# A change to a kernel

A Trainium2 kernel in Tile for eight cores. Each change is traced through the code before it is run; then its result is given, and at the end why.

## The inputs

From the reference program:

~~~python
kernel_name = 'mk_seq_postln_d1_jaxref_r8_398a40'
~~~

The reference program's inputs, by name, type and shape, before any split over the cores:

~~~text
L0_attn_x: bfloat16 [2, 1024, 128]
L0_attn_wq: bfloat16 [128, 128]
L0_attn_wk: bfloat16 [128, 128]
L0_attn_wv: bfloat16 [128, 128]
L0_attn_wgq: bfloat16 [128, 64]
L0_attn_wgk: bfloat16 [128, 64]
L0_attn_wgv: bfloat16 [128, 64]
L0_attn_r_out_w: bfloat16 [64, 128]
L0_attn_gate_local_w: bfloat16 [16, 8]
L0_attn_gate_remote_w: bfloat16 [16, 8]
L0_attn_w_out: bfloat16 [128, 128]
L0_ffn_w1_w: bfloat16 [512, 128]
L0_ffn_w1_s: bfloat16 [512]
L0_ffn_w2_w: bfloat16 [512, 128]
L0_ffn_w2_s: bfloat16 [512]
L0_ffn_h1_w: bfloat16 [512, 512]
L0_ffn_h1_s: bfloat16 [512]
L0_ffn_h2_w: bfloat16 [512, 512]
L0_ffn_h2_s: bfloat16 [512]
L0_ffn_w3_w: bfloat16 [128, 512]
L0_ffn_w3_s: bfloat16 [128]
~~~

## The kernel

This version passes the check below.

~~~python
import numpy as np
import ml_dtypes
from concourse import bass, mybir
from concourse.replica_groups import get_cc_xor_peer_info
BF = mybir.dt.bfloat16
F32 = mybir.dt.float32
ACT = mybir.ActivationFunctionType
OP = mybir.AluOpType
NEG = -1.0e30
EPS = 1e-5
SC = 1.0 / float(np.sqrt(8.0))
def input_shard_spec():
    return {"L0_attn_x": ("core_a", None, None)}
def _tables():
    p = np.arange(128)
    a = {}
    a["ident"] = np.eye(128, dtype=np.float32)
    key = (p % 32)[:, None]
    q = np.arange(32)[None, :]
    prev = np.where(key > q, 0.0, NEG)
    own = np.where(key <= q, 0.0, NEG)
    pat = np.concatenate([prev, own], 1)
    first = np.concatenate([np.full_like(prev, NEG), own], 1)
    a["mask"] = np.concatenate([first, pat], 1)
    a["hm"] = (((p // 8) % 4)[:, None] == np.arange(4)[None, :]).astype(np.float32)
    lat = np.zeros((16, 4, 128), np.float32)
    for c in range(4):
        for g in range(16):
            lat[g, c, :] = np.where((p % 64) > 16 * c + g, NEG, 0.0)
    a["lat"] = lat.reshape(16, 512)
    qg = np.zeros((16, 256), np.float32)
    for g in range(16):
        qg[g, 16 * g : 16 * g + 16] = 1.0
    a["qg"] = qg
    d = np.arange(128)
    a["vm"] = (((d // 8) % 4)[None, :] == (p // 32)[:, None]).astype(np.float32)
    a["bd"] = ((d // 8)[None, :] == (p // 8)[:, None]).astype(np.float32)
    d64 = np.arange(64)
    gv = np.zeros((128, 4, 64), np.float32)
    for hp in range(4):
        gv[:, hp, :] = (d64 // 8)[None, :] == (2 * hp + p // 64)[:, None]
    a["gv"] = gv.reshape(128, 256)
    def pack(names):
        off, o, cols = {}, 0, []
        for n in names:
            w = a[n].shape[1]
            off[n] = (o, w)
            o += w
            cols.append(a[n])
        return np.ascontiguousarray(np.concatenate(cols, 1)).astype(ml_dtypes.bfloat16), off
    return pack(["ident", "mask", "hm"]), pack(["vm", "bd", "gv"]), pack(["qg", "lat"])
def kernel(tc, ins, outs):
    nc = tc.nc
    out = outs[0]
    ET = mybir.EngineType
    i_ = {k.replace("L0_attn_", "").replace("L0_ffn_", ""): v[tuple([slice(None)] * len(v.shape))] for k, v in ins.items()}
    x = i_["x"]
    (ca_np, ca_off), (cb_np, cb_off), (cl_np, cl_off) = _tables()
    ca_dram = nc.inline_tensor(ca_np, name="const_a")
    cb_dram = nc.inline_tensor(cb_np, name="const_b")
    cl_dram = nc.inline_tensor(cl_np, name="const_l")
    WL = cl_np.shape[1]
    WA, WB = ca_np.shape[1], cb_np.shape[1]
    with tc.manual_schedule(), tc.sbuf_pool(name="sb", bufs=1) as sb, tc.psum_pool(name="ps", bufs=1) as ps:
        def T(name, shape, dt=BF):
            return sb.tile(shape, dt, name=name)
        bank = [ps.tile([128, 512], F32, name=f"bank{k}") for k in range(8)]
        every = T("every", [128, 7, 256])
        xall = T("xall", [128, 1056])
        xT = T("xT", [128, 288])
        cl = T("cl", [128, WL])
        ca = T("ca", [128, WA])
        cb = T("cb", [128, WB])
        wq, wk, wv = (T(n, [128, 128]) for n in ("wq", "wk", "wv"))
        wgq, wgk, wgv = (T(n, [128, 64]) for n in ("wgq", "wgk", "wgv"))
        r_out = T("r_out", [64, 128])
        w_out = T("w_out", [128, 128])
        gcol = T("gcol", [128, 2, 1])
        w1T, w2T = (T(n, [128, 1, 512]) for n in ("w1T", "w2T"))
        h1T, h2T = (T(n, [128, 4, 512]) for n in ("h1T", "h2T"))
        w3T = T("w3T", [128, 4, 128])
        s_bf = T("s_bf", [128, 4, 4])
        s3 = T("s3", [128, 128])
        warm = T("warm", [128, 512])
        Vm = T("Vm", [128, 9, 128])
        half = T("half", [128, 2], F32)
        tiny = T("tiny", [128, 1], F32)
        nc.sync.dma_start_transpose(out=xall[:, 32:1056].rearrange("p (o t) -> p o t", o=1), in_=x[0])
        nc.scalar.dma_start(out=ca[:], in_=ca_dram[:, :])
        nc.gpsimd.dma_start(out=wk[:], in_=i_["wk"])
        nc.scalar.dma_start(out=wq[:], in_=i_["wq"])
        nc.gpsimd.dma_start(out=wgq[:], in_=i_["wgq"])
        nc.scalar.dma_start(out=cb[:], in_=cb_dram[:, :])
        nc.gpsimd.dma_start(out=wgk[:], in_=i_["wgk"])
        nc.sync.dma_start(out=wv[:], in_=i_["wv"])
        nc.gpsimd.dma_start(out=wgv[:], in_=i_["wgv"])
        nc.vector.memset(warm[:], 0.0)
        nc.vector.memset(cl[:], 0.0)
        nc.sync.dma_start(out=cl[0:16, :], in_=cl_dram[:, :])
        with nc.allow_non_contiguous_dma(reason="per-partition scalars"):
            for k, n in enumerate(["gate_local_w", "gate_remote_w"]):
                nc.gpsimd.dma_start(out=gcol[:, k, :], in_=i_[n].rearrange("h (d o) -> (h d) o", o=1))
        nc.scalar.preload_act_table_set("natural_log_exp_and_others")
        nc.sync.dma_start_transpose(out=w1T[:], in_=i_["w1_w"])
        nc.sync.dma_start_transpose(out=w2T[:], in_=i_["w2_w"])
        nc.sync.dma_start_transpose(out=h1T[:], in_=i_["h1_w"])
        nc.sync.dma_start_transpose(out=h2T[:], in_=i_["h2_w"])
        nc.sync.dma_start_transpose(out=w3T[:], in_=i_["w3_w"])
        def A(n):
            o, w = ca_off[n]
            return ca[:, o : o + w]
        def B(n):
            o, w = cb_off[n]
            return cb[:, o : o + w]
        ident = A("ident")
        vmask = B("vm")
        gvmask = B("gv").rearrange("p (h d) -> p h d", d=64)
        def mm(o, lhsT, rhs, start=False, stop=True, **kw):
            nc.tensor.matmul(o, lhsT=lhsT, rhs=rhs, start=start, stop=stop, skip_group_check=True, **kw)
        def spin(b, n, w=512):
            for _ in range(n):
                mm(bank[b][:, 512 - w : 512], warm[:, 0:128], warm[:, 0:w], start=True)
        c_dve = nc.vector.partition_id() % 4
        nc.vector.memset(xall[:, 0:32], 0.0)
        nc.vector.memset(Vm[:], 0.0)
        nc.vector.memset(half[:], -0.5)
        hm = T("hm", [128, 4], F32)
        mask0 = T("mask0", [128, 64])
        lat = T("lat", [128, 128])
        gcf = T("gcf", [128, 2], F32)
        wgb = T("wgb", [128, 2, 128])
        s_f = T("s_f", [128, 4, 4], F32)
        w3s = T("w3s", [128, 4, 128])
        nc.gpsimd.tensor_copy(out=gcf[:], in_=gcol[:, :, 0])
        for k in range(2):
            nc.gpsimd.tensor_scalar(out=wgb[:, k, :], in0=B("bd"), scalar1=gcf[:, k : k + 1], scalar2=None, op0=OP.mult)
        nc.gpsimd.dma_start(out=r_out[:], in_=i_["r_out_w"])
        nc.gpsimd.dma_start(out=w_out[:], in_=i_["w_out"])
        with nc.allow_non_contiguous_dma(reason="per-partition scales"):
            for k, n in enumerate(["w1_s", "w2_s", "h1_s", "h2_s"]):
                nc.gpsimd.dma_start(out=s_bf[:, k, :], in_=i_[n].rearrange("(c p) -> p c", p=128))
        nc.gpsimd.dma_start(out=s3[:], in_=i_["w3_s"].rearrange("(o d) -> o d", o=1).to_broadcast([128, 128]))
        nc.gpsimd.tensor_copy(out=s_f[:], in_=s_bf[:])
        for k in range(4):
            nc.gpsimd.tensor_tensor(out=w3s[:, k, :], in0=w3T[:, k, :], in1=s3[:], op=OP.mult)
        nc.vector.tensor_copy(out=xT[:], in_=xall[:, bass.ds(c_dve * 256, 288)])
        nc.vector.tensor_copy(out=hm[:], in_=A("hm"))
        o0, _ = ca_off["mask"]
        nc.vector.tensor_copy(out=mask0[:], in_=ca[:, bass.ds((c_dve + 3) // 4 * 64 + o0, 64)])
        xo = xT[:, 32:288]
        spin(7, 6)
        Qp, Kp = bank[5], bank[4]
        mm(Qp[:, 0:256], wq[:], xo, start=True)
        mm(Kp[:, 0:288], wk[:], xT[:], start=True)
        mm(Qp[0:64, 256:512], wgq[:], xo)
        S = bank[0:4]
        for r in range(4):
            mm(
                S[r][:, 64:512].rearrange("p (b w) -> p b w", w=64), ident,
                A("mask")[:, 64:128].unsqueeze(1).to_broadcast([128, 7, 64]), start=True, stop=False,
            )
            mm(S[r][:, 0:64], ident, mask0[:], stop=False)
        Km = T("Km", [128, 9, 4, 32])
        qT = T("qT", [128, 256])
        gqT = T("gqT", [64, 256])
        kv = Kp[:, 0:288].rearrange("p (b w) -> p b w", w=32)
        nc.vector.tensor_copy(out=qT[:], in_=Qp[:, 0:256])
        for h in range(2):
            nc.scalar.activation(out=Km[:, :, h, :], in_=kv, func=ACT.Copy, scale=hm[:, h : h + 1])
        for h in range(2, 4):
            nc.vector.tensor_scalar(out=Km[:, :, h, :], in0=kv, scalar1=hm[:, h : h + 1], scalar2=None, op0=OP.mult)
        nc.scalar.activation(out=gqT[:], in_=Qp[0:64, 256:512], func=ACT.Copy)
        PG = bank[6]
        xp = xall[:, 32:1056].rearrange("p (n j) -> p j n", j=16)
        for n in range(16):
            mm(PG[:, 0:64], ident, xp[:, n, :], start=(n == 0), stop=(n == 15))
        pooled = T("pooled", [128, 2, 64])
        nc.vector.tensor_scalar(out=pooled[:], in0=PG[:, 0:64].unsqueeze(1).to_broadcast([128, 2, 64]), scalar1=1.0 / 16.0, scalar2=None, op0=OP.mult)
        nc.vector.tensor_copy(out=lat[:], in_=cl[:, bass.ds(c_dve * 128 + cl_off["lat"][0], 128)])
        mm(PG[0:64, 64:128], wgk[:], pooled[:, 0, :], start=True)
        mm(PG[:, 128:192], pooled[:].rearrange("p a n -> p (a n)"), wgv[:])
        gkm = T("gkm", [64, 4, 64])
        nc.vector.tensor_tensor(
            out=gkm[:], in0=PG[0:64, 64:128].unsqueeze(1).to_broadcast([64, 4, 64]),
            in1=hm[0:64, :].unsqueeze(2).to_broadcast([64, 4, 64]), op=OP.mult,
        )
        gvm = T("gvm", [128, 4, 64])
        nc.vector.tensor_tensor(
            out=gvm[:], in0=PG[:, 128:192].unsqueeze(1).to_broadcast([128, 4, 64]), in1=gvmask, op=OP.mult,
        )
        for r in range(4):
            for kb in range(-1, 8):
                lo = max(0, 64 * kb + 32)
                hi = min(512, 64 * kb + 96)
                q0, q1 = max(0, 32 * kb), min(256, 32 * kb + 64)
                mm(S[r][:, lo:hi], Km[32 * r : 32 * r + 32, kb + 1, :, :], qT[32 * r : 32 * r + 32, q0:q1])
        Vp = PG[:, 192:480]
        wvv = wv[:].rearrange("p (r h d) -> p r h d", r=4, h=4)
        for kb in range(9):
            for h in range(4):
                mm(
                    Vp[32 * h : 32 * h + 32, 32 * kb : 32 * kb + 32].rearrange("p (r d) -> p r d", d=8),
                    xT[:, 32 * kb : 32 * kb + 32], wvv[:, :, h, :], tile_position=(0, 32 * h),
                )
        for h in range(4):
            p0 = 32 * h
            nc.vector.tensor_copy(
                out=Vm[p0 : p0 + 32].rearrange("p k (r c) -> p (k r) c", c=32)[:, :, 8 * h : 8 * h + 8],
                in_=Vp[p0 : p0 + 32].rearrange("p (k d) -> p k d", d=8),
            )
        Zp = bank[7]
        for k in range(2):
            mm(Zp[:, 256 * k : 256 * k + 256], wgb[:, k, :], qT[:], start=(k == 0))
        Sr = bank[4:6]
        for g in range(2):
            for pp in range(2):
                mm(Sr[g][:, 256 * pp : 256 * pp + 256], lat[:], cl[:, 0:256], start=(pp == 0), stop=False)
        for hp in range(4):
            g, pp = hp // 2, hp % 2
            mm(Sr[g][:, 256 * pp : 256 * pp + 256], gkm[32 * g : 32 * g + 32, 2 * pp : 2 * pp + 2, :], gqT[32 * g : 32 * g + 32, :])
        ez = T("ez", [128, 512], F32)
        PT = [T(f"PT{r}", [128, 512]) for r in range(4)]
        PR = [T(f"PR{g}", [128, 2, 256]) for g in range(2)]
        for r in range(4):
            if r == 2:
                nc.scalar.activation(out=ez[:], in_=Zp[:], func=ACT.Exp, scale=-1.0)
            nc.scalar.activation(out=PT[r][:], in_=S[r][:], func=ACT.Exp, scale=SC)
        for g in range(2):
            nc.scalar.activation(out=PR[g][:].rearrange("p a q -> p (a q)"), in_=Sr[g][:], func=ACT.Exp, scale=SC)
        nc.vector.tensor_scalar(out=ez[:], in0=ez[:], scalar1=1.0e18, scalar2=1.0, op0=OP.min, op1=OP.add)
        nc.vector.memset(every[:], 0.0)
        onesbd = vmask[:, 0:32]
        OD = bank[6]
        for r in range(4):
            P = PT[r]
            o = OD[32 * r : 32 * r + 32, 0:256]
            dn = OD[32 * r : 32 * r + 32, 256:512]
            for kb in (0, 2, 4, 6, -1, 1, 3, 5, 7):
                lo = max(0, 64 * kb + 32)
                hi = min(512, 64 * kb + 96)
                q0, q1 = max(0, 32 * kb), min(256, 32 * kb + 64)
                mm(o[:, q0:q1], Vm[:, kb + 1, 32 * r : 32 * r + 32], P[:, lo:hi], start=(kb == 0), stop=(kb % 2 != 0), tile_position=(0, 32 * r))
            Pv = P[:].rearrange("p (b w) -> p b w", w=64)
            dv = dn.rearrange("p (b w) -> p b w", w=32)
            mm(dv, onesbd, Pv[:, :, 32:64], stop=False, tile_position=(0, 32 * r))
            mm(dv, onesbd, Pv[:, :, 0:32], tile_position=(0, 32 * r))
            if r < 3:
                spin(r, 1)
        RD = bank[7]
        for hp in range(4):
            mm(RD[0:64, 256:512], gvmask[:, hp, :], PR[hp // 2][:, hp % 2, :], start=(hp == 0), stop=(hp == 3))
        for hp in range(4):
            mm(RD[0:64, 0:256], gvm[:, hp, :], PR[hp // 2][:, hp % 2, :], stop=(hp == 3))
        sig = T("sig", [128, 512], F32)
        nc.scalar.activation(out=sig[:], in_=ez[:], func=ACT.Ln)
        ld = T("ld", [128, 256], F32)
        lr = T("lr", [64, 256], F32)
        nc.scalar.activation(out=lr[:], in_=RD[0:64, 256:512], func=ACT.Ln)
        nc.scalar.activation(out=lr[:], in_=lr[:], func=ACT.Exp, scale=-1.0)
        nc.scalar.activation(out=sig[:], in_=sig[:], func=ACT.Exp, scale=-1.0)
        nc.scalar.activation(out=ld[:], in_=OD[:, 256:512], func=ACT.Ln)
        nc.scalar.activation(out=ld[:], in_=ld[:], func=ACT.Exp, scale=-1.0)
        rem = T("rem", [64, 256])
        nc.vector.tensor_tensor(out=rem[:], in0=lr[:], in1=RD[0:64, 0:256], op=OP.mult)
        og = T("og", [128, 256], F32)
        nc.vector.tensor_tensor(out=og[:], in0=sig[:, 0:256], in1=OD[:, 0:256], op=OP.mult)
        spin(0, 5)
        Rp = bank[4][:, 0:256]
        mm(Rp, r_out[:], rem[:], start=True)
        re_ = T("re_", [128, 256])
        nc.vector.tensor_tensor(out=re_[:], in0=sig[:, 256:512], in1=Rp, op=OP.mult)
        lo_ = T("lo_", [128, 256])
        nc.vector.tensor_tensor(out=lo_[:], in0=og[:], in1=ld[:], op=OP.mult)
        xq = xo.rearrange("p (q t) -> p t q", t=2)
        lov = lo_[:].rearrange("p (q t) -> p t q", t=2)
        rev = re_[:].rearrange("p (q t) -> p t q", t=2)
        Yp = bank[5]
        for t in range(2):
            mm(Yp[:, 128 * t : 128 * t + 128], xq[:, t, :], ident, start=(t == 0), stop=False)
        for t in range(2):
            mm(Yp[:, 128 * t : 128 * t + 128], rev[:, t, :], w_out[:], stop=False)
        for t in range(2):
            mm(Yp[:, 128 * t : 128 * t + 128], lov[:, t, :], w_out[:])
        def layernorm(src, nm, dt):
            st = T("st" + nm, [128, 2, 6], F32)
            mv = T("mv" + nm, [128, 2, 2], F32)
            ve = T("ve" + nm, [128, 2], F32)
            rs = T("rs" + nm, [128, 2], F32)
            ys = T("ys" + nm, [128, 2, 128], dt)
            for t in range(2):
                nc.vector.bn_stats(out=st[:, t, :], in_=src[:, 128 * t : 128 * t + 128])
            for t in range(2):
                nc.vector.bn_aggr(out=mv[:, t, :], in_=st[:, t, :])
            nc.vector.tensor_scalar(out=ve[:], in0=mv[:, :, 1], scalar1=EPS, scalar2=None, op0=OP.add)
            nc.gpsimd.tensor_tensor(out=rs[:], in0=ve[:], in1=half[:], op=OP.pow)
            for t in range(2):
                nc.vector.tensor_scalar(
                    out=ys[:, t, :], in0=src[:, 128 * t : 128 * t + 128],
                    scalar1=mv[:, t, 0:1], scalar2=None, op0=OP.subtract,
                )
            return ys, rs
        nc.scalar.preload_act_table_set("silu_and_others")
        spin(0, 8)
        ysa, rsa = layernorm(Yp, "a", BF)
        dg = T("dg", [128, 2, 128])
        for t in range(2):
            nc.vector.tensor_scalar(out=dg[:, t, :], in0=ident, scalar1=rsa[:, t : t + 1], scalar2=None, op0=OP.mult)
        Xp = bank[4][:, 256:512]
        for t in range(2):
            mm(Xp[:, 128 * t : 128 * t + 128], ysa[:, t, :], dg[:, t, :], start=(t == 0))
        x1T = T("x1T", [128, 256])
        nc.vector.tensor_copy(out=x1T[:], in_=Xp)
        with tc.collective(replica_groups=[list(range(8))], shared_outs=[every[:]], sems=1) as cc:
            (recv,) = cc.sems
            hA = [T(f"hA{c}", [128, 256]) for c in range(4)]
            for c in range(4):
                U = bank[c]
                mm(U[:, 0:256], w1T[:, 0, 128 * c : 128 * c + 128], x1T[:], start=True)
                mm(U[:, 256:512], w2T[:, 0, 128 * c : 128 * c + 128], x1T[:])
                sg = T(f"sg{c}", [128, 256], F32)
                nc.scalar.activation(out=sg[:], in_=U[:, 0:256], func=ACT.Silu, scale=s_f[:, 0, c : c + 1])
                nc.vector.scalar_tensor_tensor(out=hA[c][:], in0=U[:, 256:512], scalar=s_f[:, 1, c : c + 1], in1=sg[:], op0=OP.mult, op1=OP.mult)
            def dense_gelu(src, wT, k, nm, banks):
                dst = [T(f"{nm}{c}", [128, 256]) for c in range(4)]
                for j in range(4):
                    for c in range(4):
                        if j < 2 or c == 0:
                            mm(bank[banks + c][:, 0:256], wT[:, j, 128 * c : 128 * c + 128], src[j][:], start=(j == 0), stop=(j == 3))
                for c in range(1, 4):
                    for j in range(2, 4):
                        mm(bank[banks + c][:, 0:256], wT[:, j, 128 * c : 128 * c + 128], src[j][:], start=(j == 0), stop=(j == 3))
                for c in range(4):
                    nc.scalar.activation(out=dst[c][:], in_=bank[banks + c][:, 0:256], func=ACT.Gelu, scale=s_f[:, k, c : c + 1])
                return dst
            nc.scalar.preload_act_table_set("gelu_and_others")
            hB = dense_gelu(hA, h1T, 2, "hB", 4)
            hC = dense_gelu(hB, h2T, 3, "hC", 0)
            Fp = bank[4]
            for t in range(2):
                mm(Fp[:, 128 * t : 128 * t + 128], x1T[:, 128 * t : 128 * t + 128], ident, start=(t == 0), stop=False)
            for j in range(4):
                for t in range(2):
                    mm(Fp[:, 128 * t : 128 * t + 128], hC[j][:, 128 * t : 128 * t + 128], w3s[:, j, :], stop=(j == 3))
            ysb, rsb = layernorm(Fp, "b", F32)
            mine = T("mine", [128, 2, 128])
            for t in range(2):
                nc.vector.tensor_scalar(out=mine[:, t, :], in0=ysb[:, t, :], scalar1=rsb[:, t : t + 1], scalar2=None, op0=OP.mult)
            m2 = mine[:].rearrange("p t d -> p (t d)")
            for arm in tc.SwitchCoreId([ET.Pool]):
                r = arm.logical % 8
                if r:
                    to = get_cc_xor_peer_info(arm.logical, r, node_id_4=arm.node_id_4)
                    cc.remote_dma(every[:, r - 1, :], m2, remote_sem=recv, pid=to.peer_pid, routing_id=to.peer_routing_id, dma_engine_mask=to.peer_dma_mask)
                else:
                    cc.wait_entry_barrier(synchronizes=[])
                    n = sum(get_cc_xor_peer_info(arm.logical + k, k, node_id_4=arm.node_id_4).peer_dma_mask.bit_count() for k in range(1, 8))
                    cc.wait_inc(recv, n, acquire=[every[:]])
        ov = out[:, :, :].rearrange("b (s p t) d -> p (b s) (t d)", p=128, t=2)
        nc.scalar.dma_start(out=ov[:, 0, :], in_=m2)
        nc.sync.dma_start(out=ov[:, 1:8, :], in_=every[:])
~~~

## The check

Each version is built for the chip and then run in the instruction-level simulator with its race detector on. The run must end, and the outputs must be finite and agree with the reference within bounds. A version can fail by a data race, a semaphore race, a deadlock, NaN or inf, wrong values, a read of memory that it has not written, or a refusal by the build. The simulator fills memory that was never written with NaN and refuses most reads of bytes that still belong to an earlier tile. Tile gives a tile its slot at its first write; tiles of one tag take their slots in the order in which the code first writes them, while other ready work may be reordered; a deadlock over slots is found when the kernel is built.

## Change 1, to the kernel above

~~~diff
--- before.py
+++ after.py
@@ -131,9 +131,11 @@
         wgb = T("wgb", [128, 2, 128])
         s_f = T("s_f", [128, 4, 4], F32)
         w3s = T("w3s", [128, 4, 128])
+        gcat = T("gcat", [128, 4, 128])
         nc.gpsimd.tensor_copy(out=gcf[:], in_=gcol[:, :, 0])
         for k in range(2):
             nc.gpsimd.tensor_scalar(out=wgb[:, k, :], in0=B("bd"), scalar1=gcf[:, k : k + 1], scalar2=None, op0=OP.mult)
+        nc.gpsimd.tensor_copy(out=gcat[:, :, 64:128], in_=gvmask)
         nc.gpsimd.dma_start(out=r_out[:], in_=i_["r_out_w"])
         nc.gpsimd.dma_start(out=w_out[:], in_=i_["w_out"])
         with nc.allow_non_contiguous_dma(reason="per-partition scales"):
@@ -148,34 +150,70 @@
         o0, _ = ca_off["mask"]
         nc.vector.tensor_copy(out=mask0[:], in_=ca[:, bass.ds((c_dve + 3) // 4 * 64 + o0, 64)])
         xo = xT[:, 32:288]
-        spin(7, 6)
-        Qp, Kp = bank[5], bank[4]
-        mm(Qp[:, 0:256], wq[:], xo, start=True)
-        mm(Kp[:, 0:288], wk[:], xT[:], start=True)
-        mm(Qp[0:64, 256:512], wgq[:], xo)
+        spin(7, 7)
+        Qp, Kp, GQp = bank[5], bank[4], bank[7]
         S = bank[0:4]
-        for r in range(4):
+        def mask_init(r):
             mm(
                 S[r][:, 64:512].rearrange("p (b w) -> p b w", w=64), ident,
                 A("mask")[:, 64:128].unsqueeze(1).to_broadcast([128, 7, 64]), start=True, stop=False,
             )
             mm(S[r][:, 0:64], ident, mask0[:], stop=False)
+        def score(r):
+            for kb in range(-1, 8):
+                lo = max(0, 64 * kb + 32)
+                hi = min(512, 64 * kb + 96)
+                q0, q1 = max(0, 32 * kb), min(256, 32 * kb + 64)
+                mm(S[r][:, lo:hi], Km[32 * r : 32 * r + 32, kb + 1, :, :], qT[32 * r : 32 * r + 32, q0:q1])
+        mm(Kp[:, 0:288], wk[:], xT[:], start=True)
+        mm(Qp[:, 0:256], wq[:], xo, start=True)
+        mask_init(0)
+        mask_init(1)
         Km = T("Km", [128, 9, 4, 32])
         qT = T("qT", [128, 256])
         gqT = T("gqT", [64, 256])
         kv = Kp[:, 0:288].rearrange("p (b w) -> p b w", w=32)
+        km = []
+        for h in range(2):
+            km.append(nc.scalar.activation(out=Km[:, :, h, :], in_=kv, func=ACT.Copy, scale=hm[:, h : h + 1]))
+        for h in range(2, 4):
+            k = nc.vector.tensor_scalar(out=Km[:, :, h, :], in0=kv, scalar1=hm[:, h : h + 1], scalar2=None, op0=OP.mult)
+            for o in km[:2]:
+                tc.declare_no_dep(k.ins, o.ins, reason="disjoint head columns of Km")
         nc.vector.tensor_copy(out=qT[:], in_=Qp[:, 0:256])
-        for h in range(2):
-            nc.scalar.activation(out=Km[:, :, h, :], in_=kv, func=ACT.Copy, scale=hm[:, h : h + 1])
-        for h in range(2, 4):
-            nc.vector.tensor_scalar(out=Km[:, :, h, :], in0=kv, scalar1=hm[:, h : h + 1], scalar2=None, op0=OP.mult)
-        nc.scalar.activation(out=gqT[:], in_=Qp[0:64, 256:512], func=ACT.Copy)
         PG = bank[6]
+        Vp = PG[:, 192:480]
+        wvv = wv[:].rearrange("p (r h d) -> p r h d", r=4, h=4)
+        for kb in range(9):
+            for h in range(4):
+                mm(
+                    Vp[32 * h : 32 * h + 32, 32 * kb : 32 * kb + 32].rearrange("p (r d) -> p r d", d=8),
+                    xT[:, 32 * kb : 32 * kb + 32], wvv[:, :, h, :], start=True, tile_position=(0, 32 * h),
+                )
+        for h in range(4):
+            p0 = 32 * h
+            dst = Vm[p0 : p0 + 32].rearrange("p k (r c) -> p (k r) c", c=32)[:, :, 8 * h : 8 * h + 8]
+            src = Vp[p0 : p0 + 32].rearrange("p (k d) -> p k d", d=8)
+            if h < 2:
+                nc.scalar.activation(out=dst, in_=src, func=ACT.Copy)
+            else:
+                nc.vector.tensor_copy(out=dst, in_=src)
+        PT = [T(f"PT{r}", [128, 512]) for r in range(4)]
+        PR = [T(f"PR{g}", [128, 2, 256]) for g in range(2)]
+        ez = T("ez", [128, 512], F32)
+        score(0)
+        mask_init(2)
+        score(1)
+        mask_init(3)
+        score(2)
+        score(3)
+        mm(GQp[0:64, 0:256], wgq[:], xo, start=True)
         xp = xall[:, 32:1056].rearrange("p (n j) -> p j n", j=16)
         for n in range(16):
             mm(PG[:, 0:64], ident, xp[:, n, :], start=(n == 0), stop=(n == 15))
         pooled = T("pooled", [128, 2, 64])
         nc.vector.tensor_scalar(out=pooled[:], in0=PG[:, 0:64].unsqueeze(1).to_broadcast([128, 2, 64]), scalar1=1.0 / 16.0, scalar2=None, op0=OP.mult)
+        nc.vector.tensor_copy(out=gqT[:], in_=GQp[0:64, 0:256])
         nc.vector.tensor_copy(out=lat[:], in_=cl[:, bass.ds(c_dve * 128 + cl_off["lat"][0], 128)])
         mm(PG[0:64, 64:128], wgk[:], pooled[:, 0, :], start=True)
         mm(PG[:, 128:192], pooled[:].rearrange("p a n -> p (a n)"), wgv[:])
@@ -184,33 +222,16 @@
             out=gkm[:], in0=PG[0:64, 64:128].unsqueeze(1).to_broadcast([64, 4, 64]),
             in1=hm[0:64, :].unsqueeze(2).to_broadcast([64, 4, 64]), op=OP.mult,
         )
-        gvm = T("gvm", [128, 4, 64])
         nc.vector.tensor_tensor(
-            out=gvm[:], in0=PG[:, 128:192].unsqueeze(1).to_broadcast([128, 4, 64]), in1=gvmask, op=OP.mult,
+            out=gcat[:, :, 0:64], in0=PG[:, 128:192].unsqueeze(1).to_broadcast([128, 4, 64]), in1=gvmask, op=OP.mult,
         )
-        for r in range(4):
-            for kb in range(-1, 8):
-                lo = max(0, 64 * kb + 32)
-                hi = min(512, 64 * kb + 96)
-                q0, q1 = max(0, 32 * kb), min(256, 32 * kb + 64)
-                mm(S[r][:, lo:hi], Km[32 * r : 32 * r + 32, kb + 1, :, :], qT[32 * r : 32 * r + 32, q0:q1])
-        Vp = PG[:, 192:480]
-        wvv = wv[:].rearrange("p (r h d) -> p r h d", r=4, h=4)
-        for kb in range(9):
-            for h in range(4):
-                mm(
-                    Vp[32 * h : 32 * h + 32, 32 * kb : 32 * kb + 32].rearrange("p (r d) -> p r d", d=8),
-                    xT[:, 32 * kb : 32 * kb + 32], wvv[:, :, h, :], tile_position=(0, 32 * h),
-                )
-        for h in range(4):
-            p0 = 32 * h
-            nc.vector.tensor_copy(
-                out=Vm[p0 : p0 + 32].rearrange("p k (r c) -> p (k r) c", c=32)[:, :, 8 * h : 8 * h + 8],
-                in_=Vp[p0 : p0 + 32].rearrange("p (k d) -> p k d", d=8),
-            )
         Zp = bank[7]
         for k in range(2):
             mm(Zp[:, 256 * k : 256 * k + 256], wgb[:, k, :], qT[:], start=(k == 0))
+        for r in range(4):
+            if r == 2:
+                nc.scalar.activation(out=ez[:], in_=Zp[:], func=ACT.Exp, scale=-1.0)
+            nc.scalar.activation(out=PT[r][:], in_=S[r][:], func=ACT.Exp, scale=SC)
         Sr = bank[4:6]
         for g in range(2):
             for pp in range(2):
@@ -218,13 +239,6 @@
         for hp in range(4):
             g, pp = hp // 2, hp % 2
             mm(Sr[g][:, 256 * pp : 256 * pp + 256], gkm[32 * g : 32 * g + 32, 2 * pp : 2 * pp + 2, :], gqT[32 * g : 32 * g + 32, :])
-        ez = T("ez", [128, 512], F32)
-        PT = [T(f"PT{r}", [128, 512]) for r in range(4)]
-        PR = [T(f"PR{g}", [128, 2, 256]) for g in range(2)]
-        for r in range(4):
-            if r == 2:
-                nc.scalar.activation(out=ez[:], in_=Zp[:], func=ACT.Exp, scale=-1.0)
-            nc.scalar.activation(out=PT[r][:], in_=S[r][:], func=ACT.Exp, scale=SC)
         for g in range(2):
             nc.scalar.activation(out=PR[g][:].rearrange("p a q -> p (a q)"), in_=Sr[g][:], func=ACT.Exp, scale=SC)
         nc.vector.tensor_scalar(out=ez[:], in0=ez[:], scalar1=1.0e18, scalar2=1.0, op0=OP.min, op1=OP.add)
@@ -244,18 +258,14 @@
             dv = dn.rearrange("p (b w) -> p b w", w=32)
             mm(dv, onesbd, Pv[:, :, 32:64], stop=False, tile_position=(0, 32 * r))
             mm(dv, onesbd, Pv[:, :, 0:32], tile_position=(0, 32 * r))
-            if r < 3:
-                spin(r, 1)
         RD = bank[7]
         for hp in range(4):
-            mm(RD[0:64, 256:512], gvmask[:, hp, :], PR[hp // 2][:, hp % 2, :], start=(hp == 0), stop=(hp == 3))
-        for hp in range(4):
-            mm(RD[0:64, 0:256], gvm[:, hp, :], PR[hp // 2][:, hp % 2, :], stop=(hp == 3))
+            mm(RD[:, 0:256], gcat[:, hp, :], PR[hp // 2][:, hp % 2, :], start=(hp == 0), stop=(hp == 3))
         sig = T("sig", [128, 512], F32)
         nc.scalar.activation(out=sig[:], in_=ez[:], func=ACT.Ln)
         ld = T("ld", [128, 256], F32)
         lr = T("lr", [64, 256], F32)
-        nc.scalar.activation(out=lr[:], in_=RD[0:64, 256:512], func=ACT.Ln)
+        nc.scalar.activation(out=lr[:], in_=RD[64:128, 0:256], func=ACT.Ln)
         nc.scalar.activation(out=lr[:], in_=lr[:], func=ACT.Exp, scale=-1.0)
         nc.scalar.activation(out=sig[:], in_=sig[:], func=ACT.Exp, scale=-1.0)
         nc.scalar.activation(out=ld[:], in_=OD[:, 256:512], func=ACT.Ln)
@@ -264,7 +274,7 @@
         nc.vector.tensor_tensor(out=rem[:], in0=lr[:], in1=RD[0:64, 0:256], op=OP.mult)
         og = T("og", [128, 256], F32)
         nc.vector.tensor_tensor(out=og[:], in0=sig[:, 0:256], in1=OD[:, 0:256], op=OP.mult)
-        spin(0, 5)
+        spin(0, 4)
         Rp = bank[4][:, 0:256]
         mm(Rp, r_out[:], rem[:], start=True)
         re_ = T("re_", [128, 256])
~~~

### Trace

1. The diff, hunk by hunk.
 - New tile `gcat` [128,4,128] bf16. GpSimd copies `gvmask` into columns 64:128.
 - `spin(7, 6)` becomes 7; `GQp` is bank 7; `mask_init` and `score` become functions; Kp (bank 4) is issued before Qp (bank 5).
 - The `Km` fill now has a `km` list and `tc.declare_no_dep`. `qT` comes after it.
 - Vp (bank 6, columns 192:480) moves up with `start=True`. The Vm copies are split between ScalarE and VectorE.
 - Scores and masks interleave on banks 0 to 3. The `gqT` projection goes to bank 7.
 - `gvm` becomes `gcat[:, :, 0:64]`. The PT and ez exponentials move before Sr.
 - The four `spin(r, 1)`-style fillers go. RD becomes one [128,256] group; `lr` reads RD[64:128]; `spin(0, 5)` becomes 4.

2. `gcat`: who writes which bytes? GpSimd reads `gvmask` (in `cb`, SBUF) and writes [128,4,64]; VectorE writes columns 0:64 from PG columns 128:192. Each hp slice is therefore 128 fully written columns before RD reads it. GpSimd touches no PSUM here. It grows SBUF by 1024 bytes per partition while `gvm` (512) goes, which is small growth.

3. RD: `mm(RD[:, 0:256], gcat[:, hp, :], PR..., start=(hp == 0), stop=(hp == 3))`. K=128, M=128, N=256. Output rows 0:64 hold the old numerator and rows 64:128 the old denominator. hp=0 clears bank 7 on all quadrants; hp=1 to 3 add. `lr` on ScalarE reads 64 partitions from 64 and writes 64 from 0, both on quadrant starts. `rem` multiplies `lr` by RD[0:64], as it should. Values agree.

4. Bank 7 life up to RD: spin, GQp, the `gqT` read, Zp, the `ez` read, RD. Zp k=0 has `start=True` over four quadrants, so k=1 finds clear bits at columns 256:512 and overwrites. Each handover from PE to a reader and back is a tracked access to the same tile. GQp covers [64,256], precisely what `gqT` copies.

5. Bank 6: does `start=True` on every Vp matmul lose anything? Each of 36 outputs (kb=0, 4, 8; h=0..3) is written once, with no accumulation. Clearing affects bits, not data, as the Trainium skill's PSUM page states. PG n=0 then clears the bank on four quadrants and n=1..15 accumulate in columns 0:64. The wgk matmul clears quadrants 0 and 1 again, after `pooled` has read its result. Columns 128:192 have clear bits in all quadrants, so `wgv` overwrites. Closed.

6. Banks 0 to 3: `mask_init(r)` starts at columns 64:512, then columns 0:64 without start, overwriting cleared bits. `score(r)` then adds. For r=0, kb=-1 gives columns 0:32 and queries 0:32; kb=3 gives 224:288 and 96:160; kb=7 gives 480:512 and 224:256. Every `mask_init(r)` precedes `score(r)` in PE order: 0,1 first, 2 after score(0), 3 after score(1). Closed.

7. Could the new order deadlock? PE: Kp, Qp, masks, Vp, scores, GQp, pool, wgk, wgv, Zp, Sr. VectorE: Km 2 and 3, qT, Vm 2 and 3, pooled, gqT, lat, gkm, gcat. ScalarE: Km 0 and 1, Vm 0 and 1, PT0, PT1, ez, PT2, PT3, PR. PG waits for Vm copies, which need only Vp; `gkm` needs wgk; Sr needs `gkm` and `gqT`; PR needs Sr. Every wait points to work earlier in this listing, so no cycle.

8. The split Vm copies: ScalarE takes partitions 0:64 and VectorE 64:128. The zero memset of Vm is earlier on VectorE and writes the same tile, so the ScalarE copies receive a dependency on it. No declaration touches these.

9. The Km fill. ScalarE: `nc.scalar.activation(out=Km[:, :, h, :], in_=kv, ...)` for h=0,1. VectorE: `nc.vector.tensor_scalar(out=Km[:, :, h, :], in0=kv, ...)` for h=2,3, followed by `tc.declare_no_dep(k.ins, o.ins, reason="disjoint head columns of Km")`. Do the writes overlap? Of each 128-column block, h=0 takes 0:32, h=1 32:64, h=2 64:96, h=3 96:128. The stated reason holds for the SBUF output.

10. What else do the pairs share? `kv` is `Kp[:, 0:288]`, bank 4, all 128 partitions, all four quadrants. The declaration names instructions, not a tile: all four pairs (h=2 and 3 against h=0 and 1) lose their edge. Is any other order left? ScalarE's Km 0 waits for Kp's matmul and `hm`; VectorE's Km 2 waits for Kp and its own earlier copies. Neither waits for the other; VectorE no longer has `qT` in front. Both become ready when Kp lands.

11. Does read against read matter? The PSUM page of the Trainium skill says ScalarE and VectorE reading one bank and quadrant at once raises a collision with wrong data, reads against reads included. In the earlier code the dependencies of Tile held such a pair apart; here the declaration takes that away. Each reads 288 columns twice, so the streams overlap for hundreds of nanoseconds. The disjoint Km columns do not close this.

12. Remaining: `spin(0, 4)` and the dropped fillers write only scratch results. The collective and the layernorms are untouched.

13. Weighing: the layout, accumulation bits and queue orders hold. The one open place is bank 4, read by two engines with their order declared away. The forecast is a PSUM bank conflict there; the remaining doubt is whether the declaration also lifts the bank's ordering and whether two reads are reported.

Verdict before the run: it fails with a data race (chance of passing: 40 in 100).

### Result

The version failed with a data race.

~~~text
concourse.bass_interp.WorkerRaceCondition: Worker process crashed during simulation: 1 (exit code 1), 2 (exit code 1), 3 (exit code 1), 4 (exit code 1), 5 (exit code 1), 6 (exit code 1), 7 (exit code 1), 8 (exit code 1)
Worker 1 raised bass_rust.PsumBankConflict: PSUM bank conflict (core 0): DVE READ(bank4_106) and the earlier Activation READ(bank4_106) both use PSUM bank 4, partitions 0-31, and nothing orders them: the earlier instruction is Activation instruction #4 and engine DVE is only synchronized with Activation instructions through #0. Two engines may not access one 2048-byte PSUM bank within the same 32-partition quadrant at the same time, reads included and whether or not their bytes overlap (here partitions 0-127 on Activation and 0-127 on DVE): the bank is one single-ported RAM per partition and t [cut]
Prior Instruction I-204 : ACT Activation wait:S[PE_88]>=8 out=[dt.bfloat16@Km_201_set:[[1152, 128], [128, 9], [1, 32]]] in=[dt.float32@bank4_106_set:[[512, 128], [1, 288]], 0, dt.float32@hm_161_set:[[4, 128], [1, 1]], 0] func=ActivationFunctionType.Copy  layer=timed_kernel
Current Instruction I-206 : DVE TensorScalarPtr wait:S[PE_88]>=8 out=[dt.bfloat16@Km_201_set+64:[[1152, 128], [128, 9], [1, 32]]] in=[dt.float32@bank4_106_set:[[512, 128], [1, 288]], dt.float32@hm_161_set+2:[[4, 128], [1, 1]]] op0=AluOpType.mult reverse0=False op1=AluOpType.bypass reverse1=False apply_transpose=False is_tensor_scalar_addr=False is_scalar_tensor_tensor=False is_tensor_tensor_scan=False negate_second_output=False  layer=timed_kernel
Prior Instruction Traceback:
File "kernel.py", line 178, in kernel
km.append(nc.scalar.a
~~~

## Trying a fix

Steps 10 and 11 found it. I-204 is the h=0 ScalarE fill; I-206, writing Km+64 with hm+2, is h=2 on VectorE. Both read bank4_106 columns 0:288. `tc.declare_no_dep` removed their order; removing that declaration restores it for all four pairs.

~~~diff
--- before.py
+++ after.py
@@ -179,6 +179,4 @@
         for h in range(2, 4):
             k = nc.vector.tensor_scalar(out=Km[:, :, h, :], in0=kv, scalar1=hm[:, h : h + 1], scalar2=None, op0=OP.mult)
-            for o in km[:2]:
-                tc.declare_no_dep(k.ins, o.ins, reason="disjoint head columns of Km")
         nc.vector.tensor_copy(out=qT[:], in_=Qp[:, 0:256])
         PG = bank[6]
~~~

Without the declaration, the two VectorE fills wait for the ScalarE reads of bank 4, as in the passing kernel. The four fills, the split Vm copies and `gcat` stay. No new tile or backward wait appears. The Vm copies use different quadrants of bank 6 and keep their tracked order. The remaining risk is a later fault hidden by this early stop, in the bank 7 reuse or the merged RD group. Chance of passing: 90 in 100.

The patched version passed the check.

The run confirms that the declaration was the fault and that no other fault lay behind it in the simulator; the patched version was not run on a chip. It cures the fault with no more order than bank 4 needs. It gives up the declared overlap of the two engines' `Km` fills and leaves the list `km` unused. The moved `qT`, the split Vm copies and `gcat` stay. The printed code has no other `declare_no_dep`.

## Why change 1 failed

The rule comes from the message and the PSUM page of the Trainium skill: two engines may not use one bank in the same quadrant at once, reads included.

In the kernel before the change the same two readers of `kv` stood without any declaration, so Tile ordered them by bank.

A chip would be affected if the reads overlap: the skill page measured ScalarE-read with VectorE-read raising `PSUM_COLLISION`, with colliding reads returning wrong data. This kernel on a chip is not run.

The trace in hindsight. Steps 9 to 11 decided it. Step 13's doubts are settled: the declaration also lifts the bank's ordering, and two reads are reported.

Step 1 is false in "The four `spin(r, 1)`-style fillers go": `if r < 3:` makes three. Step 7's "Every wait points to work earlier in this listing" is false as written, since the list is grouped by engine and the scores on PE wait for `Km` and `qT`, which are listed later; but no cycle appears, and the patched version passed. Its "which need only Vp" is also too narrow: the Vm copies wait for the zero memset of `Vm` as well, as step 8 says of the ScalarE copies. Its PE list puts all the masks before Vp, but `mask_init(2)` and `mask_init(3)` come after Vp, between the scores, as step 6 has it. In step 5 the count of 36 outputs is right, but it comes from all nine values of `kb`, not from the three in its parenthesis.

To carry over. When a dependency between two instructions is declared away because their outputs are disjoint, check all their other operands too, also for a PSUM bank in common where no bytes are shared; two engines that access one PSUM bank in the same quadrant, reads included, still need an order.
